# Spectral image mixing with two expert layers and a directional recurrent convolution

A Trainium2 kernel in raw Bass, and a series of changes to it. Each change is traced through the code, then its result is given.

The kernel keeps the whole image in the SBUF buffers `RA`, `RB`, `RCD` and `RE` and reuses them from phase to phase. It normalises, transforms along width and height, mixes the frequencies in eight chunks and transforms back; an expert layer, four directional sweeps of a row convolution and a second expert layer follow. The tensor engine's products and transposes go through the eight banks of `PS`, and the scalar and vector engines share the work of draining them. The sync and GpSimd queues move weights, rows and columns, and GpSimd also squares some groups and adds part of the convolution output. Every order between engines is an explicit semaphore count.

## The inputs

The reference program's inputs, by name, type and shape:

~~~text
x: float32 [8, 32, 64, 64]
L0_conv_w1_real: float32 [32, 32, 32, 32]
L0_conv_w1_imag: float32 [32, 32, 32, 32]
L0_conv_w2_real: float32 [32, 32, 32, 32]
L0_conv_w2_imag: float32 [32, 32, 32, 32]
L0_ffn_gate_w: float32 [16, 32]
L0_ffn_gate_b: float32 [16]
L0_ffn_weight1: float32 [16, 33, 128]
L0_ffn_weight2: float32 [16, 129, 32]
L1_conv_w_d: float32 [32, 32, 9]
L1_conv_b_d: float32 [32]
L1_conv_w_u: float32 [32, 32, 9]
L1_conv_b_u: float32 [32]
L1_conv_w_r: float32 [32, 32, 9]
L1_conv_b_r: float32 [32]
L1_conv_w_l: float32 [32, 32, 9]
L1_conv_b_l: float32 [32]
L1_ffn_gate_w: float32 [16, 32]
L1_ffn_gate_b: float32 [16]
L1_ffn_weight1: float32 [16, 33, 128]
L1_ffn_weight2: float32 [16, 129, 32]
~~~

## The kernel

This version passes the check below. Parts that the changes do not touch are left out, as marked.

~~~python
from contextlib import ExitStack
import numpy as np
import concourse.bass as bass
from concourse import mybir
B, C, H, W = 8, 32, 64, 64
P = 128
BL, BH = P // C, B * C // P
TOK = H * W
KY = W // 2
NE, NHID = 16, 128
Q = 4
HO = H // Q
TAPS = 9
NT = TOK // P
BANK = 512
NW = 4
WRUN = W // NW
KYC = 4
NCH = KY // KYC
X8 = H // 2 // Q
WCOLS = 2 * X8 * KYC * 2 * C
NF = BH * TOK
LN_C_EPS, LN_T_EPS = (1e-6, 1e-6), 1e-5
MASKED = -3.0e38
F32 = mybir.dt.float32
BF16 = mybir.dt.bfloat16
ALU = mybir.AluOpType
ACT = mybir.ActivationFunctionType
AX_X = mybir.AxisListType.X
def build_kernel(nc, x_in, dft, wspec, conv_w, conv_b, gate_w, gate_b, w1, w2, b2, own, out):
    with ExitStack() as ctx:
        def sb(name, shape, dt=F32):
            return ctx.enter_context(nc.sbuf_tensor(name, shape, dt))
        def sem(name):
            return ctx.enter_context(nc.semaphore(name))
        RA, RB, RCD = sb("RA", [P, NF]), sb("RB", [P, NF]), sb("RCD", [P, 2 * NF])
        RC, RD = RCD[:, 0:NF], RCD[:, NF:2 * NF]
        RE = sb("RE", [P, 3 * WCOLS])
        PS = ctx.enter_context(nc.psum_tensor("PS", [P, 8, BANK], F32))
# ... lines 40 to 85 left out
        s_rt, s_rr = sem("rsum_turned"), sem("rsum_row_copied")
        s_rb, s_rp = sem("rsum_spread"), sem("rsum_rep_copied")
        s_pl, s_pc = sem("pooled_full"), sem("pooled_copied")
        s_h, s_g = sem("hidden_full"), sem("gelu_done")
        s_o, s_ob = sem("experts_full"), sem("experts_biased")
        s_ot, s_os = sem("experts_turned"), sem("experts_spread")
        s_sc, s_ad = sem("scatter_full"), sem("scatter_added")
        s_ff, s_fd = sem("follower_full"), sem("follower_drained")
        s_st, s_cv = sem("state_ready"), sem("conv_ready")
        s_row, s_arc = sem("row_fetched"), sem("row_archived")
        s_ph = [sem(f"columns_in{j}") for j in range(Q)]
        s_php = [sem(f"columns_in_pool{j}") for j in range(Q)]
        s_co = [sem(f"conv_out{i}") for i in range(NW)]
        s_cop = sem("conv_out_pool")
        s_x3, s_x3d, s_out = sem("conv_added_pool"), sem("conv_added_dve"), sem("stored")
        N_SET, N_PAR = 6, 7
        def blk(region, n):
            return region[:, n * P:(n + 1) * P]
        def banks(b0, nb):
            return PS[:, b0:b0 + nb, :].rearrange("p k c -> p (k c)")
        XB = RB[:, :].rearrange("p (s x z r q b) -> p s x z r q b", s=2, x=X8, z=2 * KYC, r=2, q=Q)
        Z = RCD[:, :].rearrange("p (c x w n) -> p c x w n", c=NCH, x=X8, w=2)
        V = RA[:, :].rearrange("p (c x a r n) -> p c x a r n", c=NCH, x=X8, a=2, r=2)
        V_of_b = RA[:, :].rearrange("p (c m b) -> p c m b", c=NCH, b=B)
        WR = RE[:, :].rearrange("p (s a x y n) -> p s a x y n", s=3, a=2, x=X8, y=KYC)
        imtmp = RE[:, 0:2 * 1024].rearrange("p (s n) -> p s n", s=2)
        square = RE[:, 2 * WCOLS:3 * WCOLS].rearrange("p (s n) -> p s n", s=2)
        LT = RD[:, 0:TOK].rearrange("p (t h n) -> p t h n", h=BH, t=NT)
        L = (RB[:, 0:TOK], RC[:, 0:TOK])
        L2, E = RD[:, 0:TOK], RD[:, TOK:2 * TOK]
        WTOK = RE[:, 0:WCOLS].rearrange("p (t n) -> p t n", t=NT)
        XW = RD.rearrange("p (i b o v) -> p i b o v", i=Q, b=B, o=HO)
        XV = RE[:, 0:NF].rearrange("p (j b o v) -> p j b o v", j=Q, b=B, o=HO)
        XF = RB[:, :].rearrange("p (v j b o) -> p (v j) b o", v=HO, j=Q, b=B)
        CO = RD.rearrange("p (k i w t o) -> p k i w t o", k=NW, i=Q, w=WRUN, t=BH)
        X3 = RA[:, :].rearrange("p (k t i w o) -> p k t i w o", k=NW, t=BH, i=Q, w=WRUN)
        rowb = RE[:, NF:NF + 4 * P].rearrange("p (s b v) -> p s b v", s=4, b=B)
        def by_run(ap, k):
            return ap.rearrange("p (o i w) -> p i w o", o=HO, i=Q)[:, :, W - WRUN * (k + 1):W - WRUN * k, :]
        G_T1 = 0
        G_LT = (8, 12)
        LN0, EX0 = (0, 16), (8, 24)
        POOL_GROUPS = (1, 3, 5)
        LNS, EXS = (0, 13), (8, 21)
        def slot(j):
            return banks(2 * (j % 4), 2)
        def wait_drained(eng, j):
            eng.wait_ge(s_da, j // 2 + 1)
            if j >= 1:
                eng.wait_ge(s_dd, (j + 1) // 2)
        def wait_one_drained(eng, j):
            eng.wait_ge(s_dd if j % 2 else s_da, j // 2 + 1)
        def turn_slot(g):
            return banks(2 * (g % 2), 2)
        def dft_slot(g):
            return banks(4 + 2 * (g % 2), 2)
        def f1_pairs(g, i):
            o = RC.rearrange("p (t k r h) -> p t h r k", t=BH, k=KY, r=2)[:, g // 4, 16 * (g % 4):16 * (g % 4) + 16]
            return [(o, i.rearrange("p (h r k) -> p h r k", r=2, k=KY))]
        def t1_pairs(j):
            g = j - G_T1
            return [(RA[:, 1024 * g:1024 * g + 1024], slot(j))]
        def xb_pairs(c, bh):
            pairs = []
            for bl in range(BL):
                for q in range(Q):
                    i = PS[C * bl:C * bl + C, 2 * (c % 2) + bh, :].rearrange("p (z q r x) -> p q z r x", q=Q, r=2, x=X8)
                    o = XB[C * q:C * q + C, c % 2, :, :, :, q, bh * BL + bl].rearrange("p x z r -> p z r x")
                    pairs.append((o, i[:, q]))
            return pairs
        def z_bank(c, k):
            return RCD[:, 2048 * c + BANK * k:2048 * c + BANK * (k + 1)]
        def t2_pairs(c):
            pairs = []
            for bh in range(BH):
                o = RB[:, :].rearrange("p (t k b o) -> p t b k o", t=BH, k=KY, b=BL)[:, bh, :, KYC * c:KYC * c + KYC]
                i = turn_slot(c)[:, BANK * bh:BANK * (bh + 1)].rearrange("p (b y o) -> p b y o", b=BL, y=KYC)
                pairs.append((o, i))
            return pairs
        def if2_pairs(g):
            o = RD.rearrange("p (t h r k) -> p t k r h", t=BH, h=H, r=2)[:, g % 2, 8 * (g // 2):8 * (g // 2) + 8]
            return [(o, dft_slot(g).rearrange("p (k r h) -> p k r h", k=8, r=2))]
        def t3_pairs(g):
            return [(RB[:, 1024 * g:1024 * g + 1024], turn_slot(g))]
        def xw_pairs(g, i):
            i = i.rearrange("p (b o i v) -> p i b o v", b=BL, o=4, i=Q)
            return [(XW[:, k, :, 4 * (g % 4):4 * (g % 4) + 4, :].rearrange("p (b t) o v -> p t b o v", t=BH)[:, g // 4],
                     i[:, k]) for k in range(Q)]
        def ln_slot(g):
            return banks(2 * (g % 4), 2)
        def lt_pair(l, j):
            g = j - G_LT[l]
            if l == 0:
                return L[0][:, 1024 * g:1024 * g + 1024], slot(j)
            return by_run(L[1], g), slot(j).rearrange("p (i w o) -> p i w o", i=Q, w=WRUN)
        def part(x, l, g):
            if l == 0:
                return x[:, 1024 * g:1024 * g + 1024]
            return x.rearrange("p (h w) -> p h w", w=W)[:, :, W - WRUN * (g + 1):W - WRUN * g]
        CW = (E, RC[:, TOK:2 * TOK])
        def centred(l, g):
            return RB[:, 1024 * (7 - g):1024 * (8 - g)] if l else RA[:, 1024 * g:1024 * g + 1024]
        def row_count(s, t):
            return 127 * (s // 2) + 63 * (s % 2) + t + 1
        def row_at(image, s, q, u):
            if s % 2:
                q, u = HO - 1 - q, Q - 1 - u
            if image is XF:
                return XF[:, bass.ds(Q * q + u, 1)].rearrange("p a b o -> p (a b) o")
            qs = bass.ds(q, 1)
            if image is XW:
                return XW[:, u, :, qs, :].rearrange("p b o v -> p b (o v)")
            return XV[:, u, :, :, qs].rearrange("p b o v -> p b (o v)")
        SRC, DST = (XW, XW, XV, XF), (XW, XW, XF, XF)
        MOVED = (5, 5, 4, 2)
        def on_pool(n, m):
            return m == 3 or (m == 2 and n % 2 == 0)
        def wait_columns(eng, j):
            share = sum(on_pool(j, i) for i in range(Q))
            eng.wait_ge(s_ph[j], 16 * (Q * len(MOVED) - share))
            eng.wait_ge(s_php[j], 16 * share)
        def move_rows(eng, n, mine, sems):
            o1 = HO - sum(MOVED[:n])
            o0 = o1 - MOVED[n]
            eng.wait_ge(s_arc, 63 + 63 - Q * o0)
            for j in range(Q):
                for i in range(Q):
                    if mine(j, i):
                        eng.dma_start(XV[C * i:C * i + C, j, :, o0:o1, :],
                                      XW[C * j:C * j + C, i, :, o0:o1, :]).then_inc(sems[j], 16)
        def move_columns(eng, v0, v1, mine, done):
            k = NW - 1 - v0 // (HO // NW)
            w0 = Q * v0 % WRUN
            eng.wait_ge(s_arc, 3 * 63 + 63 - Q * v0)
            for i in range(Q):
                for bl in range(BL):
                    if mine(i, bl):
                        eng.dma_start(CO[C * bl:C * bl + C, k, i, w0:w0 + Q * (v1 - v0)],
                                      XF[C * i:C * i + C, Q * v0:Q * v1, BH * bl:BH * bl + BH, :]
                                      ).then_inc(done, 16)
        def add_conv(eng, k, bh, done):
            eng.tensor_tensor(X3[:, k, bh], CO[:, k, :, :, bh], by_run(RC[:, TOK * bh:TOK * (bh + 1)], k),
                              ALU.add).then_inc(done, 1)
        block = ctx.enter_context(nc.Block())
        @block.sync
        def _(sp):
            for g in range(8):
                sp.dma_start(RA[:, 1024 * g:1024 * g + 1024], x_in[:, 1024 * g:1024 * g + 1024]).then_inc(s_x[g], 16)
            for c in range(2):
                sp.dma_start(RE[:, WCOLS * c:WCOLS * (c + 1)], wspec[c]).then_inc(s_wc[c], 16)
            for o, i in ((conv_sb, conv_w), (convb_sb, conv_b), (gate_sb, gate_w), (gateb_sb, gate_b),
                         (w2_sb, w2), (b2_sb, b2), (own_sb, own)):
                sp.dma_start(o[:], i).then_inc(s_par, 16)
            sp.dma_start(w1_sb[:], w1[0]).then_inc(s_w1[0], 16)
            for c in range(2, NCH):
# ... lines 241 to 244 left out
                sp.dma_start(RE[:, WCOLS * (c % 3):WCOLS * (c % 3 + 1)], wspec[c]).then_inc(s_wc[c % 3], 16)
            sp.wait_ge(s_t0, NCH)
            sp.wait_ge(s_t1, NCH)
            sp.dma_start(RC, x_in).then_inc(s_xr, 16)
            sp.wait_ge(s_h, 1)
            sp.dma_start(w1_sb[:], w1[1]).then_inc(s_w1[1], 16)
# ... lines 251 to 256 left out
            for i in range(NW):
                sp.wait_ge(s_ad, 16 + 4 * (i + 1))
                sp.dma_start(out[:, 2048 * i:2048 * i + 2048], RA[:, 2048 * i:2048 * i + 2048]).then_inc(s_out, 16)
            sp.wait_ge(s_out, 16 * NW)
        @block.gpsimd
        def _(pool):
            pool.memset(RB[:, :], 0.0).then_inc(s_zero, 1)
            def squares(l):
                for g in POOL_GROUPS:
                    pool.wait_ge(s_xc, 8 * l + g + 1)
                    pool.wait_ge(s_sum, EX0[l] + g - 1)
                    xc = centred(l, g)
                    pool.tensor_tensor(square[:, 1, 0:1024], xc, xc, ALU.mult).then_inc(s_sqp, 1)
            squares(0)
            move_rows(pool, len(MOVED) - 1, on_pool, s_php)
            for k in range(NW - 1):
                pool.wait_ge(s_co[k], 16 * Q * BL)
                for bh in range(BH):
                    add_conv(pool, k, bh, s_x3)
# ... lines 276 to 278 left out
        def _(pe):
            def group(j, ins, rhs):
                for n, lhs in enumerate(ins):
                    if rhs is None:
                        m = pe.transpose(blk(slot(j), n), lhs, ident)
                    else:
                        m = pe.matmul(blk(slot(j), n), lhs, rhs, start=True, stop=True)
                m.then_inc(s_full, 1)
            def norm_tokens(ln, src, follow):
                def centre_group(g):
                    if ln == 0:
                        pe.wait_ge(s_x[g], 16)
                    else:
                        pe.wait_ge(s_ad, min(14 + g, 16))
                    if g >= 4:
                        pe.wait_ge(s_fd, 8 * ln + g - 3)
                    for n in range(8):
                        m = pe.matmul(blk(ln_slot(g), n), src(g, n), centre, start=True, stop=True)
                    m.then_inc(s_cen, 1)
                for g in range(4):
                    centre_group(g)
                for g in range(8):
                    pe.wait_ge(s_nrm, 8 * ln + g + 1)
                    follow(g).then_inc(s_ff, 1)
                    if 1 <= g < 5:
                        centre_group(g + 3)
            def keep_warm(bank, n):
                for _ in range(n):
                    pe.matmul(PS[:, bank, 0:P], warm[:, :], warm[:, :], start=True, stop=True)
            pe.wait_ge(s_set, N_SET)
            keep_warm(7, 24)
            pe.wait_ge(s_dft, 16)
            def dft_w(g):
                for n in range(8):
                    m = pe.matmul(blk(ln_slot(g), n), blk(RD, 8 * g + n), fwd_w, start=True, stop=True)
                return m
            norm_tokens(0, lambda g, n: blk(RA, 8 * g + n), dft_w)
            for g in range(8):
                if g < 4:
                    pe.wait_ge(s_fd, 8)
                else:
                    wait_one_drained(pe, G_T1 + g - 4)
                group(G_T1 + g, [blk(RC, 8 * g + n) for n in range(8)], None)
            def spectrum(c):
                if c == 0:
                    wait_drained(pe, G_T1 + 7)
                if c >= 2:
                    pe.wait_ge(s_xbd, c - 1)
                    pe.wait_ge(s_xba, c - 1)
                for bh in range(BH):
                    for y in range(KYC):
                        m = pe.matmul(blk(PS[:, 2 * (c % 2) + bh, :], y), blk(RA, bh * KY + c * KYC + y), fwd_h,
                                      start=True, stop=True)
                m.then_inc(s_f2, 1)
            def mix(c):
                pe.wait_ge(s_xbd, c + 1)
                pe.wait_ge(s_xba, c + 1)
                pe.wait_ge(s_wc[c % 3], 16 * (c // 3 + 1))
                for k in range(4):
                    if c >= 1:
                        pe.wait_ge(s_md if k < 2 else s_ma, 2 * (c - 1) + k % 2 + 1)
                    for n in range(8):
                        x, y = divmod(8 * k + n, KYC)
                        for a in range(2):
                            o = PS[64 * a:64 * a + 64, 4 + k, :].rearrange("p (x w y o) -> p x y w o", x=2, w=2, y=KYC)
                            m = pe.matmul(o[:, x % 2, y],
                                          XB[:, c % 2, x, 2 * y + a].rearrange("p r q b -> p (r q b)"),
                                          WR[:, c % 3, a, x, y, :], start=True, stop=True)
                    m.then_inc(s_mix, 1)
            spectrum(0)
            for c in range(NCH):
                if c + 1 < NCH:
                    spectrum(c + 1)
                mix(c)
            for c in range(NCH):
                if c == 0:
                    pe.wait_ge(s_xbd, NCH)
                    pe.wait_ge(s_xba, NCH)
                pe.wait_ge(s_md, 2 * NCH if c else 2)
                pe.wait_ge(s_ma, 2 * NCH if c else 2)
                if c >= 2:
                    pe.wait_ge(s_comb, c - 1)
                    pe.wait_ge(s_tmp, c - 1)
                for w, s in ((0, s_t0), (1, s_t1)):
                    for x in range(X8):
                        m = pe.transpose(blk(banks(4 * (c % 2) + 2 * w, 2), x), Z[:, c, x, w], ident)
                    m.then_inc(s, 1)
            pe.wait_ge(s_comb, NCH)
            pe.wait_ge(s_tmp, NCH)
            def turn(g, ins):
                for n, lhs in enumerate(ins):
                    m = pe.transpose(blk(turn_slot(g), n), lhs, ident)
                m.then_inc(s_tf, 1)
            def turn_spectrum(c):
                if c >= 2:
                    pe.wait_ge(s_td, c - 1)
                turn(c, [V_of_b[:, c, :, b] for b in range(B)])
            def dft_h(g):
                pe.wait_ge(s_td, 2 * (g // 2) + 2)
                if g >= 2:
                    pe.wait_ge(s_dr, g - 1)
                for n in range(8):
                    m = pe.matmul(blk(dft_slot(g), n), blk(RB, KY * (g % 2) + 8 * (g // 2) + n), inv_h,
                                  start=True, stop=True)
                m.then_inc(s_df, 1)
            for c in range(4):
                turn_spectrum(c)
            for g in range(8):
                dft_h(g)
                if g % 2 and g < 5:
                    turn_spectrum(g + 3)
                    turn_spectrum(g + 4)
            def turn_image(g):
                if g == 0:
                    pe.wait_ge(s_dr, 7)
                if g == 4:
                    pe.wait_ge(s_dr, 8)
                pe.wait_ge(s_td, 8 + max(g - 1, 0))
                turn(g, [blk(RD, 8 * g + n) for n in range(8)])
            def dft_w_back(g):
                pe.wait_ge(s_td, 8 + g + 1)
                if g < 2:
                    pe.wait_ge(s_dr, 7 + g)
                else:
                    pe.wait_ge(s_res, g - 1)
                for n in range(8):
                    m = pe.matmul(blk(dft_slot(g), n), blk(RB, 8 * g + n), inv_w, start=True, stop=True)
                m.then_inc(s_if1, 1)
            turn_image(0)
            turn_image(1)
            for g in range(8):
                dft_w_back(g)
                if g + 2 < 8:
                    turn_image(g + 2)
            pe.wait_ge(s_res, 8)
            pe.wait_ge(s_par, 16 * N_PAR)
            for l in range(2):
                m = pe.matmul(PS[:, l, 0:BL * NE], centre, gate_sb[:, l, :], start=True, stop=True)
            m.then_inc(s_gp, 1)
            def experts(l):
                pe.wait_ge(s_gpc, 3)
                if l == 1:
                    pe.wait_ge(s_st, row_count(3, H - 1))
                for g in range(8):
                    if l == 1:
                        if g < 6:
                            pe.wait_ge(s_x3, 2 * (g // 2) + 2)
                        else:
                            pe.wait_ge(s_x3d, 2)
                    if g >= 2:
# ... lines 429 to 442 left out
                pe.wait_ge(s_rs, l + 1)
                pe.transpose(PS[0:1, 6, 0:P], rsum[:, :], ident).then_inc(s_rt, 1)
                def pool_tokens(g):
                    pe.wait_ge(s_wtd, 4 * l + g + 1)
                    for t in range(8 * g, 8 * g + 8):
                        for bh in range(BH):
                            m = pe.matmul(PS[:, 4 + bh, 0:P], blk(centred(l, 2 * (t // 8) + bh), t % 8), WTOK[:, t, :],
                                          start=(t == 0), stop=(t == NT - 1))
                    return m
                for g in range(4):
                    pe.wait_ge(s_ord if l else s_msk, g + 1)
                    if g >= 2:
                        pe.wait_ge(s_wtd, 4 * l + g - 1)
                    for n in range(8):
                        m = pe.transpose(blk(banks(2 * (g % 2), 2), n), blk(CW[l], 8 * g + n), ident)
                    m.then_inc(s_wt, 1)
                    if g == 1:
                        pe.wait_ge(s_rr, l + 1)
                        pe.matmul(PS[0:C, 7, 0:P], ones[:, :], rs_row[:, :], start=True, stop=True).then_inc(s_rb, 1)
                    if g >= 1:
                        pool_tokens(g - 1)
                pool_tokens(3).then_inc(s_pl, 1)
                keep_warm(3, 16)
                pe.wait_ge(s_pc, l + 1)
                pe.wait_ge(s_w1[l], 16)
# ... lines 468 to 477 left out
                pe.transpose(PS[:, 4, 0:C], eout[:, :, :].rearrange("p b e -> p (b e)"),
                             ident[0:C, 0:C]).then_inc(s_ot, 1)
                keep_warm(3, 10)
                pe.wait_ge(s_os, l + 1)
                for k in range(16):
                    if k >= 4:
                        pe.wait_ge(s_ad, 16 * l + k - 3)
                    if l == 0:
                        bh, ch = divmod(k, 8)
# ... lines 487 to 489 left out
                    pe.matmul(PS[:, 4 + k % 4, :], espread[:, BL * bh:BL * bh + BL, :].rearrange("p b o -> p (b o)"), rhs,
                              start=True, stop=True).then_inc(s_sc, 1)
            experts(0)
            def turn_rows(g):
                for n in range(8):
                    bl, hb = divmod(n, 2)
                    m = pe.transpose(blk(ln_slot(g), n), blk(RA, 8 * g + BL * hb + bl), ident)
                return m
            norm_tokens(1, lambda g, n: RC[:, 1024 * g + BANK * (n // Q) + n % Q:1024 * g + BANK * (n // Q + 1):Q],
                        turn_rows)
            pe.wait_ge(s_fd, 16)
            for s in range(4):
                def step(q, u):
                    pe.wait_ge(s_st, row_count(s, Q * q + u - 1))
                    for d in range(3):
                        m = pe.matmul(PS[:, u % 2, 0:P].rearrange("p (b v) -> p b v", b=B), conv_sb[:, s, d, :],
                                      state[:, (u + 1 + s) % 2, :, d:d + HO], start=(d == 0), stop=(d == 2))
                    m.then_inc(s_cv, 1)
                    for _ in range(4):
                        pe.matmul(PS[:, 2, 0:P], warm[:, :], warm[:, :], start=True, stop=True)
# ... lines 510 to 516 left out
        def _(act):
            act.dma_start(dft_sb[:], dft).then_inc(s_dft, 16)
            def root(n, first, width, eps):
                act.wait_ge(s_sum, n + 1)
                act.activation(std[:, first:first + width], sums[:, first:first + width], ACT.Sqrt, bias=eps,
                               scale=1.0 / C).then_inc(s_std, 1)
            def norm_tokens(ln, pairs):
                def drain_follower(g):
                    act.wait_ge(s_ff, 8 * ln + g + 1)
                    for o, i in pairs(g, ln_slot(g)):
                        m = act.copy(o, i)
                    m.then_inc(s_fd, 1)
                for g in range(8):
                    if g == 4:
                        drain_follower(0)
                    if g >= 4:
                        drain_follower(g - 3)
                    act.wait_ge(s_cen, 8 * ln + g + 1)
                    if LN0[ln] + g >= 2:
                        act.wait_ge(s_sum, LN0[ln] + g - 1)
                    act.activation(square[:, g % 2, 0:1024], ln_slot(g), ACT.Square).then_inc(s_sq, 1)
                    if g >= 1:
                        root(LN0[ln] + g - 1, 32 * (g - 1), 32, eps_sb[:, 0:1])
                root(LN0[ln] + 7, 224, 32, eps_sb[:, 0:1])
                for g in range(5, 8):
                    drain_follower(g)
            def drain(j, pairs):
                act.wait_ge(s_full, j + 1)
                for o, i in pairs(j):
                    m = act.copy(o, i)
                m.then_inc(s_da, 1)
            act.wait_ge(s_set, N_SET)
            norm_tokens(0, f1_pairs)
            for j in range(G_T1, G_T1 + 8, 2):
                drain(j, t1_pairs)
            def spread(c):
                act.wait_ge(s_f2, c + 1)
                if c == 0:
                    act.wait_ge(s_zero, 1)
                if c >= 2:
                    act.wait_ge(s_mix, 4 * (c - 1))
                for o, i in xb_pairs(c, 1):
                    m = act.copy(o, i)
                m.then_inc(s_xba, 1)
            spread(0)
            for c in range(NCH):
                if c + 1 < NCH:
                    spread(c + 1)
                for k in (2, 3):
                    act.wait_ge(s_mix, 4 * c + k + 1)
                    act.copy(z_bank(c, k), PS[:, 4 + k, :]).then_inc(s_ma, 1)
            for c in range(NCH):
                act.wait_ge(s_t1, c + 1)
                if c >= 2:
                    act.wait_ge(s_comb, c - 1)
                act.copy(imtmp[:, c % 2, :], banks(4 * (c % 2) + 2, 2)).then_inc(s_tmp, 1)
            for first, pairs in ((0, t2_pairs), (8, t3_pairs)):
                for g in range(8):
# ... lines 575 to 578 left out
            def experts(l):
                for g in range(8):
                    act.wait_ge(s_pr, 8 * l + g + 1)
                    xc = PS[:, 4 * (g % 2):4 * (g % 2) + 4, 0:384].rearrange("p k (j n) -> p k j n", j=2)[:, :, :, 0:P]
                    t0, bh = 8 * (g // 2), g % 2
                    raw = PS[:, 4 * (g % 2):4 * (g % 2) + 4, 0:384].rearrange("p k (j n) -> p k j n", j=2)[:, :, :, P:]
                    act.copy(LT[:, t0:t0 + 8, bh, :].rearrange("p (k j) n -> p k j n", j=2), raw)
                    if g not in POOL_GROUPS:
                        act.wait_ge(s_sum, EX0[l] + g - 1)
                        act.activation(square[:, g % 2, 0:1024].rearrange("p (k j n) -> p k j n", k=4, j=2), xc,
                                       ACT.Square).then_inc(s_sq, 1)
                    act.copy(centred(l, g).rearrange("p (k j n) -> p k j n", k=4, j=2), xc).then_inc(s_xc, 1)
                    if g >= 1:
                        root(EX0[l] + g - 1, 32 * (g - 1), 32, eps_sb[:, 1:2])
                root(EX0[l] + 7, 224, 32, eps_sb[:, 1:2])
                for j in range(G_LT[l], G_LT[l] + 4):
                    act.wait_ge(s_full, j + 1)
                    o, i = lt_pair(l, j)
                    act.activation(o, i, ACT.Identity, bias=gateb_sb[:, l:l + 1]).then_inc(s_ld, 1)
                act.wait_ge(s_nm, l + 1)
                act.activation(E, L[l], ACT.Exp, bias=negmax[:, :], accum_out=expsum[:, :]).then_inc(s_exp, 1)
                if l == 1:
                    for k in range(NW):
                        act.wait_ge(s_msk, 4 + k + 1)
                        act.copy(CW[1][:, 1024 * k:1024 * k + 1024].rearrange("p (i w o) -> p i w o", i=Q, w=WRUN),
                                 by_run(E, k)).then_inc(s_ord, 1)
                act.wait_ge(s_rt, l + 1)
                act.copy(rs_row[:, :], PS[0:1, 6, 0:P]).then_inc(s_rr, 1)
                act.wait_ge(s_rb, l + 1)
                act.copy(rs_rep[:, :], PS[0:C, 7, 0:P]).then_inc(s_rp, 1)
                act.wait_ge(s_h, l + 1)
                act.activation(hid[:, :, :].rearrange("p e b -> p (e b)"), PS[:, 6, 0:P], ACT.Gelu).then_inc(s_g, 1)
            act.wait_ge(s_par, 16 * N_PAR)
            experts(0)
            norm_tokens(1, xw_pairs)
            for s in range(4):
                def fetch(s, q, u):
                    act.activation(rowb[:, u], row_at(SRC[s], s, q, u), ACT.Identity,
                                   bias=convb_sb[:, s:s + 1]).then_inc(s_row, 1)
                def archive(q, u):
                    act.copy(row_at(DST[s], s, q, u), state[:, (u + s) % 2, :, 1:1 + HO]).then_inc(s_arc, 1)
                def step(q, u):
                    act.wait_ge(s_st, row_count(s, Q * q + u))
                    fetch(s, q + (u + 1) // Q, (u + 1) % Q)
                    archive(q, u)
                if s == 0:
                    act.wait_ge(s_fd, 16)
                    fetch(s, 0, 1)
                elif s == 2:
# ... lines 628 to 647 left out
        def _(dve):
# ... lines 649 to 654 left out
            def norm_tokens(ln):
                def total(g):
                    dve.wait_ge(s_sq, LNS[ln] + g + 1)
                    dve.tensor_reduce(sums[:, 32 * g:32 * g + 32],
                                      square[:, g % 2, 0:1024].rearrange("p (a c) -> p a c", c=C), AX_X,
                                      ALU.add).then_inc(s_sum, 1)
                total(0)
                for g in range(8):
                    if g < 7:
                        total(g + 1)
                    r = rstd[:, 32 * g:32 * g + 32]
                    dve.wait_ge(s_std, LN0[ln] + g + 1)
                    dve.reciprocal(r, std[:, 32 * g:32 * g + 32]).then_inc(s_rec, 1)
                    dve.wait_ge(s_rec, LN0[ln] + g + 1)
                    if ln == 0:
                        m = dve.tensor_tensor(RD[:, 1024 * g:1024 * g + 1024].rearrange("p (a c) -> p a c", c=C),
                                              ln_slot(g).rearrange("p (a c) -> p a c", c=C),
                                              r.unsqueeze(2).to_broadcast([P, 32, C]), ALU.mult)
                    else:
                        for hb in range(2):
                            k = slice(BANK * hb, BANK * (hb + 1))
                            m = dve.tensor_tensor(
                                RA[:, 1024 * g:1024 * g + 1024][:, k].rearrange("p (b j c) -> p j b c", b=BL, j=Q),
                                ln_slot(g)[:, k].rearrange("p (j b c) -> p j b c", b=BL, j=Q),
                                r[:, 16 * hb:16 * hb + 16].rearrange("p (j b) -> p j b", b=BL).unsqueeze(3)
                                .to_broadcast([P, Q, BL, C]), ALU.mult)
                    m.then_inc(s_nrm, 1)
            def drain(j, pairs):
                dve.wait_ge(s_full, j + 1)
                for o, i in pairs(j):
                    m = dve.tensor_copy(o, i)
                m.then_inc(s_dd, 1)
            norm_tokens(0)
            for j in range(G_T1 + 1, G_T1 + 8, 2):
                drain(j, t1_pairs)
            def spread(c):
                dve.wait_ge(s_f2, c + 1)
                if c == 0:
                    dve.wait_ge(s_zero, 1)
                if c >= 2:
                    dve.wait_ge(s_mix, 4 * (c - 1))
                for o, i in xb_pairs(c, 0):
                    m = dve.tensor_copy(o, i)
                m.then_inc(s_xbd, 1)
            spread(0)
            for c in range(NCH):
                if c + 1 < NCH:
                    spread(c + 1)
                for k in (0, 1):
                    dve.wait_ge(s_mix, 4 * c + k + 1)
                    dve.tensor_copy(z_bank(c, k), PS[:, 4 + k, :]).then_inc(s_md, 1)
            for c in range(NCH):
                dve.wait_ge(s_t0, c + 1)
                dve.wait_ge(s_tmp, c + 1)
                by_re = banks(4 * (c % 2), 2).rearrange("p (x a r n) -> p x a r n", x=X8, a=2, r=2)
                by_im = imtmp[:, c % 2, :].rearrange("p (x a r n) -> p x a r n", x=X8, a=2, r=2)
                dve.tensor_tensor(V[:, c, :, :, 0, :], by_re[:, :, :, 0, :], by_im[:, :, :, 1, :], ALU.subtract)
                dve.tensor_tensor(V[:, c, :, :, 1, :], by_re[:, :, :, 1, :], by_im[:, :, :, 0, :],
                                  ALU.add).then_inc(s_comb, 1)
            for g in range(8):
                dve.wait_ge(s_df, g + 1)
                for o, i in if2_pairs(g):
                    m = dve.tensor_copy(o, i)
                m.then_inc(s_dr, 1)
            dve.wait_ge(s_xr, 16)
            for g in range(8):
                dve.wait_ge(s_if1, g + 1)
                x1 = RC[:, 1024 * g:1024 * g + 1024]
                dve.tensor_tensor(x1, dft_slot(g), x1, ALU.add).then_inc(s_res, 1)
            dve.wait_ge(s_par, 16 * N_PAR)
            dve.tensor_scalar(negb_sb[:, :], convb_sb[:, :], -1.0, None, ALU.mult).then_inc(s_gpc, 1)
            dve.tensor_copy(proj[:, :, 0:P], centre.unsqueeze(1).to_broadcast([P, 2, P])).then_inc(s_gpc, 1)
            dve.wait_ge(s_gp, 1)
            dve.tensor_copy(proj[:, :, P:], PS[:, 0:2, 0:BL * NE]).then_inc(s_gpc, 1)
            def experts(l):
                def total(g):
                    if g in POOL_GROUPS:
                        dve.wait_ge(s_sqp, 3 * l + g // 2 + 1)
                    else:
                        dve.wait_ge(s_sq, EXS[l] + (g + 1) // 2 + 1)
                    dve.tensor_reduce(sums[:, 32 * g:32 * g + 32],
                                      square[:, g % 2, 0:1024].rearrange("p (a c) -> p a c", c=C), AX_X,
                                      ALU.add).then_inc(s_sum, 1)
                def scale(g):
                    t0, bh = 8 * (g // 2), g % 2
                    r = rstd[:, :].rearrange("p (t h b) -> p h t b", h=BH, b=BL)[:, bh, t0:t0 + 8, :]
                    dve.wait_ge(s_std, EX0[l] + g + 1)
                    dve.reciprocal(r, std[:, 32 * g:32 * g + 32].rearrange("p (t b) -> p t b", b=BL)
                                   ).then_inc(s_rec, 1)
                    dve.wait_ge(s_rec, EX0[l] + g + 1)
                    lt = LT[:, t0:t0 + 8, bh, :].rearrange("p t (b e) -> p t b e", e=NE)
                    dve.tensor_tensor(lt, lt, r.unsqueeze(3).to_broadcast([P, 8, BL, NE]), ALU.mult).then_inc(s_lg, 1)
                total(0)
                for g in range(8):
# ... lines 749 to 751 left out
                    if l == 1 and g == 3:
                        share = sum(on_pool(i, bl) for i in range(Q) for bl in range(BL))
                        dve.wait_ge(s_cop, 16 * share)
                        dve.wait_ge(s_co[NW - 1], 16 * (2 * Q * BL - share))
                        for bh in range(BH):
                            add_conv(dve, NW - 1, bh, s_x3d)
                for g in range(4):
                    dve.wait_ge(s_ld, 4 * l + g + 1)
                    dve.max(cand[:, 8 * g:8 * g + 8], part(L[l], l, g)).then_inc(s_pm, 1)
                dve.wait_ge(s_pm, 4 * l + 4)
                dve.max(top8[:, :], cand[:, :]).then_inc(s_mx, 1)
                dve.wait_ge(s_mx, l + 1)
                dve.tensor_scalar(negmax[:, :], top8[:, 0:1], -1.0, None, ALU.mult).then_inc(s_nm, 1)
                dve.match_replace(L2, top8[:, :], L[l], MASKED).then_inc(s_rep, 1)
                dve.wait_ge(s_exp, l + 1)
                dve.reciprocal(rsum[:, :], expsum[:, :]).then_inc(s_rs, 1)
                dve.wait_ge(s_rep, l + 1)
                for g in range(4):
                    left, chosen = (part(x, l, g) for x in (L2, E))
                    dve.scalar_tensor_tensor(out=chosen, in0=left, scalar=MASKED / 2, in1=chosen,
                                             op0=ALU.is_le, op1=ALU.mult).then_inc(s_msk, 1)
                for g in range(4):
                    dve.wait_ge(s_wt, 4 * l + g + 1)
                    dve.tensor_tensor(WTOK[:, 8 * g:8 * g + 8, :].rearrange("p t (b e) -> p (t b) e", e=NE),
                                      banks(2 * (g % 2), 2).rearrange("p (a e) -> p a e", e=NE),
                                      rstd[:, 64 * g:64 * g + 64].unsqueeze(2).to_broadcast([P, 64, NE]),
                                      ALU.mult).then_inc(s_wtd, 1)
                dve.wait_ge(s_pl, l + 1)
                dve.wait_ge(s_rp, l + 1)
                for b in range(B):
                    bh, bl = divmod(b, BL)
                    m = dve.tensor_tensor(pooled[0:C, b, :], PS[C * bl:C * bl + C, 4 + bh, NE * b:NE * b + NE],
                                          rs_rep[:, NE * b:NE * b + NE], ALU.mult)
                m.then_inc(s_pc, 1)
                dve.wait_ge(s_o, l + 1)
                dve.tensor_tensor(eout[:, :, :].rearrange("p b e -> p e b"),
                                  PS[0:C, 7, 0:P].rearrange("p (e b) -> p e b", b=B),
                                  b2_sb[:, l, :].unsqueeze(2).to_broadcast([C, NE, B]), ALU.add).then_inc(s_ob, 1)
                dve.wait_ge(s_ot, l + 1)
                dve.scalar_tensor_tensor(out=espread[:, :, :],
                                         in0=PS[:, 4, 0:C].unsqueeze(1).to_broadcast([P, B, C]),
                                         scalar=rsum[:, :], in1=own_sb[:, :].unsqueeze(2).to_broadcast([P, B, C]),
                                         op0=ALU.mult, op1=ALU.mult).then_inc(s_os, 1)
                for k in range(16):
                    dve.wait_ge(s_sc, 16 * l + k + 1)
                    if l == 0:
                        x2 = RC[:, BANK * k:BANK * (k + 1)]
                        dve.tensor_tensor(x2, PS[:, 4 + k % 4, :], x2, ALU.add).then_inc(s_ad, 1)
                    else:
                        run, half, bh = k // 4, k // 2 % 2, k % 2
                        x4 = RA[:, 2048 * run + 1024 * bh + BANK * half:2048 * run + 1024 * bh + BANK * (half + 1)]
                        dve.tensor_tensor(x4, PS[:, 4 + k % 4, :], x4, ALU.add).then_inc(s_ad, 1)
            experts(0)
            norm_tokens(1)
            for s in range(4):
                if s % 2 == 0:
                    if s == 0:
                        dve.wait_ge(s_fd, 16)
                    else:
                        wait_columns(dve, 0)
                    dve.tensor_copy(state[:, 0, :, 1:1 + HO], row_at(SRC[s], s, 0, 0)).then_inc(s_st, 1)
                def step(q, u):
                    dve.wait_ge(s_cv, 63 * s + Q * q + u)
                    dve.wait_ge(s_row, 63 * s + Q * q + u)
                    dve.scalar_tensor_tensor(out=state[:, (u + s) % 2, :, 1:1 + HO],
                                             in0=PS[:, u % 2, 0:P].rearrange("p (b v) -> p b v", b=B),
                                             scalar=negb_sb[:, s:s + 1], in1=rowb[:, u],
                                             op0=ALU.max, op1=ALU.add).then_inc(s_st, 1)
                for u in range(1, Q):
                    step(0, u)
# ... lines 822 to 844 left out
def banded(w):
    m = np.zeros((Q, C, 3, Q, C), w.dtype)
    for d in range(3):
        for i in range(Q):
            for j in range(Q):
                k = Q * (d - 1) + i - j + TAPS // 2
                if 0 <= k < TAPS:
                    m[i, :, d, j, :] = w[:, :, k].T
    return m.reshape(P, 3, P)
def kernel(**inputs):
# ... lines 855 to 861 left out
    conv_b = np.stack([np.tile(a[f"L1_conv_b_{s}"], Q) for s in "durl"], 1)
# ... lines 863 to 866 left out
    gate_b = np.stack([np.tile(a[f"L{l}_ffn_gate_b"], B) for l in range(2)], 1)
# ... lines 868 to 875 left out
    args = [nc.dram_tensor(k, v.shape, F32, kind="ExternalInput").ap() for k, v in arrays.items()]
    args.append(nc.dram_tensor("out", (P, NF), F32, kind="ExternalOutput").ap())
# ... lines 878 to 883 left out
~~~

## The check

Each version is built for the chip and then run in the instruction-level simulator with its race detector on. The run must end, and the outputs must be finite and agree with the reference within bounds. A version can fail by a data race (a PSUM bank conflict among them), a semaphore race, a deadlock, NaN or inf, wrong values, a read of memory that it has not written, or a refusal by the build. The simulator fills memory that was never written with NaN and refuses most reads of bytes that still belong to an earlier tile.

## Change 1, to the kernel above

~~~diff
--- before.py
+++ after.py
@@ -313,10 +313,15 @@
                     m = pe.matmul(blk(ln_slot(g), n), blk(RD, 8 * g + n), fwd_w, start=True, stop=True)
                 return m
             norm_tokens(0, lambda g, n: blk(RA, 8 * g + n), dft_w)
+            pe.wait_ge(s_fd, 8)
+            pe.wait_ge(s_par, 16 * N_PAR)
+            for l in range(2):
+                m = pe.matmul(PS[:, 6 + l, 0:BL * NE], centre, gate_sb[:, l, :], start=True, stop=True)
+            m.then_inc(s_gp, 1)
             for g in range(8):
-                if g < 4:
-                    pe.wait_ge(s_fd, 8)
-                else:
+                if g == 3:
+                    pe.wait_ge(s_gpc, 1)
+                if g >= 4:
                     wait_one_drained(pe, G_T1 + g - 4)
                 group(G_T1 + g, [blk(RC, 8 * g + n) for n in range(8)], None)
             def spectrum(c):
@@ -410,13 +415,10 @@
                 dft_w_back(g)
                 if g + 2 < 8:
                     turn_image(g + 2)
-            pe.wait_ge(s_res, 8)
-            pe.wait_ge(s_par, 16 * N_PAR)
-            for l in range(2):
-                m = pe.matmul(PS[:, l, 0:BL * NE], centre, gate_sb[:, l, :], start=True, stop=True)
-            m.then_inc(s_gp, 1)
             def experts(l):
-                pe.wait_ge(s_gpc, 3)
+                if l == 0:
+                    pe.wait_ge(s_gpc, 3)
+                    pe.wait_ge(s_res, 8)
                 if l == 1:
                     pe.wait_ge(s_st, row_count(3, H - 1))
                 for g in range(8):
@@ -685,6 +687,8 @@
                     m = dve.tensor_copy(o, i)
                 m.then_inc(s_dd, 1)
             norm_tokens(0)
+            dve.wait_ge(s_gp, 1)
+            dve.tensor_copy(proj[:, :, P:], PS[:, 6:8, 0:BL * NE]).then_inc(s_gpc, 1)
             for j in range(G_T1 + 1, G_T1 + 8, 2):
                 drain(j, t1_pairs)
             def spread(c):
@@ -703,6 +707,8 @@
                 for k in (0, 1):
                     dve.wait_ge(s_mix, 4 * c + k + 1)
                     dve.tensor_copy(z_bank(c, k), PS[:, 4 + k, :]).then_inc(s_md, 1)
+            dve.tensor_scalar(negb_sb[:, :], convb_sb[:, :], -1.0, None, ALU.mult).then_inc(s_gpc, 1)
+            dve.tensor_copy(proj[:, :, 0:P], centre.unsqueeze(1).to_broadcast([P, 2, P])).then_inc(s_gpc, 1)
             for c in range(NCH):
                 dve.wait_ge(s_t0, c + 1)
                 dve.wait_ge(s_tmp, c + 1)
@@ -721,11 +727,6 @@
                 dve.wait_ge(s_if1, g + 1)
                 x1 = RC[:, 1024 * g:1024 * g + 1024]
                 dve.tensor_tensor(x1, dft_slot(g), x1, ALU.add).then_inc(s_res, 1)
-            dve.wait_ge(s_par, 16 * N_PAR)
-            dve.tensor_scalar(negb_sb[:, :], convb_sb[:, :], -1.0, None, ALU.mult).then_inc(s_gpc, 1)
-            dve.tensor_copy(proj[:, :, 0:P], centre.unsqueeze(1).to_broadcast([P, 2, P])).then_inc(s_gpc, 1)
-            dve.wait_ge(s_gp, 1)
-            dve.tensor_copy(proj[:, :, P:], PS[:, 0:2, 0:BL * NE]).then_inc(s_gpc, 1)
             def experts(l):
                 def total(g):
                     if g in POOL_GROUPS:
~~~

The change moves the gate matmuls and the building of `proj` and `negb_sb` from after the inverse transform to earlier points, using banks 6 and 7 of `PS`. Two things are to be checked: whether the copy into `proj` has read banks 6 and 7 before `group` writes them again, and whether `convb_sb` and `gate_sb` are known to have landed before each is read.

After `norm_tokens(0, ...)` the tensor engine waits for `s_fd` at 8, when every follower has been drained from its `ln_slot`, so the gate matmuls may write banks 6 and 7. Their `s_gp` increment releases the copy from `PS[:, 6:8, 0:BL * NE]`. That copy makes the first of three `s_gpc` increments: the other two stand after the `z_bank` loop, and the Trainium skill's page "PSUM — Partial Sum Buffer" states that the vector engine's queue is strict FIFO. `slot(0)` to `slot(2)` are banks 0 to 5, and `slot(3)` is banks 6 and 7. At `g == 3` the engine waits for `s_gpc` at 1, so the copy has read both banks. The copy stands behind `norm_tokens(0)` and waits for `s_gp`, raised before the first `group`, so no circle forms.

Seven loads raise `s_par` by 16 each, and `pe.wait_ge(s_par, 16 * N_PAR)` asks for all 112 before `gate_sb` is read. The vector engine reads `convb_sb` after its `s_gp` wait, which those 112 precede. `experts(0)` still waits for `s_gpc` at 3, which counts both parts of `proj`.

Verdict: it passes the check.

Result: the version passed the check.

## Change 2, on top of change 1

~~~diff
--- before.py
+++ after.py
@@ -326,6 +326,8 @@
                 group(G_T1 + g, [blk(RC, 8 * g + n) for n in range(8)], None)
             def spectrum(c):
                 if c == 0:
+                    wait_one_drained(pe, G_T1 + 4)
+                    keep_warm(0, 20)
                     wait_drained(pe, G_T1 + 7)
                 if c >= 2:
                     pe.wait_ge(s_xbd, c - 1)
@@ -354,6 +356,8 @@
             for c in range(NCH):
                 if c + 1 < NCH:
                     spectrum(c + 1)
+                if c == 0:
+                    keep_warm(7, 30)
                 mix(c)
             for c in range(NCH):
                 if c == 0:
@@ -415,10 +419,13 @@
                 dft_w_back(g)
                 if g + 2 < 8:
                     turn_image(g + 2)
+            pe.wait_ge(s_res, 8)
+            pe.wait_ge(s_par, 16 * N_PAR)
+            for l in range(2):
+                m = pe.matmul(PS[:, l, 0:BL * NE], centre, gate_sb[:, l, :], start=True, stop=True)
+            m.then_inc(s_gp, 1)
             def experts(l):
-                if l == 0:
-                    pe.wait_ge(s_gpc, 3)
-                    pe.wait_ge(s_res, 8)
+                pe.wait_ge(s_gpc, 3)
                 if l == 1:
                     pe.wait_ge(s_st, row_count(3, H - 1))
                 for g in range(8):
~~~

The change adds two `keep_warm` runs around `spectrum` and issues the gate matmuls and the `s_res` wait again before `experts`. Two things are to be checked: whether banks 0 and 7 hold no undrained turn output when `keep_warm` writes them, and whether the second gate matmuls into banks 0 and 1 and the second `s_gp` increment leave `proj` and every wait correct.

`slot(4)` is `banks(0, 2)`, and `wait_one_drained(pe, G_T1 + 4)` takes the even branch: `s_da` at 3. The scalar engine drains `j` = 0, 2, 4, 6, so its third increment follows the read of bank 0, and `keep_warm(0, 20)` overwrites drained data. Bank 7 belongs to `slot(7)`. `wait_drained(pe, G_T1 + 7)` asks for `s_da` at 4 and `s_dd` at 4, all eight drains, before `keep_warm(7, 30)`. `spectrum(0)` and `mix(0)` rewrite these banks with `start=True`.

The last turn into banks 0 and 1 is `turn_image(6)`. `t3_pairs(6)` moves it into the `RB` columns that `dft_w_back(6)` reads after `s_td` at 15, so the second gate matmuls meet no pending reader. They raise `s_gp` to 2, while `dve.wait_ge(s_gp, 1)` was met by the first increment and took `proj` from banks 6 and 7. The second product changes neither `proj` nor `s_gpc`, whose three increments come from the vector engine. `pe.wait_ge(s_res, 8)` now stands before these matmuls, hence still before `experts(0)`.

Verdict: it passes the check.

Result: the version passed the check.

## Change 3, on top of change 1

~~~diff
--- before.py
+++ after.py
@@ -361,20 +361,19 @@
                     pe.wait_ge(s_xba, NCH)
                 pe.wait_ge(s_md, 2 * NCH if c else 2)
                 pe.wait_ge(s_ma, 2 * NCH if c else 2)
-                if c >= 2:
-                    pe.wait_ge(s_comb, c - 1)
-                    pe.wait_ge(s_tmp, c - 1)
-                for w, s in ((0, s_t0), (1, s_t1)):
+                for w, full, read in ((1, s_t1, s_tmp), (0, s_t0, s_comb)):
+                    if c >= 2:
+                        pe.wait_ge(read, c - 1)
                     for x in range(X8):
                         m = pe.transpose(blk(banks(4 * (c % 2) + 2 * w, 2), x), Z[:, c, x, w], ident)
-                    m.then_inc(s, 1)
-            pe.wait_ge(s_comb, NCH)
-            pe.wait_ge(s_tmp, NCH)
+                    m.then_inc(full, 1)
+            pe.wait_ge(s_tmp, NCH - 1)
             def turn(g, ins):
                 for n, lhs in enumerate(ins):
                     m = pe.transpose(blk(turn_slot(g), n), lhs, ident)
                 m.then_inc(s_tf, 1)
             def turn_spectrum(c):
+                pe.wait_ge(s_comb, max(c + 1, NCH - 1))
                 if c >= 2:
                     pe.wait_ge(s_td, c - 1)
                 turn(c, [V_of_b[:, c, :, b] for b in range(B)])
@@ -388,6 +387,8 @@
                 m.then_inc(s_df, 1)
             for c in range(4):
                 turn_spectrum(c)
+            pe.wait_ge(s_comb, NCH)
+            pe.wait_ge(s_tmp, NCH)
             for g in range(8):
                 dft_h(g)
                 if g % 2 and g < 5:
@@ -418,6 +419,8 @@
             def experts(l):
                 if l == 0:
                     pe.wait_ge(s_gpc, 3)
+                    pe.wait_ge(s_res, 6)
+                    keep_warm(0, 16)
                     pe.wait_ge(s_res, 8)
                 if l == 1:
                     pe.wait_ge(s_st, row_count(3, H - 1))
@@ -458,6 +461,8 @@
                     for n in range(8):
                         m = pe.transpose(blk(banks(2 * (g % 2), 2), n), blk(CW[l], 8 * g + n), ident)
                     m.then_inc(s_wt, 1)
+                    if g < 2:
+                        keep_warm(7, 14)
                     if g == 1:
                         pe.wait_ge(s_rr, l + 1)
                         pe.matmul(PS[0:C, 7, 0:P], ones[:, :], rs_row[:, :], start=True, stop=True).then_inc(s_rb, 1)
@@ -767,16 +772,29 @@
                 dve.wait_ge(s_exp, l + 1)
                 dve.reciprocal(rsum[:, :], expsum[:, :]).then_inc(s_rs, 1)
                 dve.wait_ge(s_rep, l + 1)
-                for g in range(4):
+                def mask(g):
                     left, chosen = (part(x, l, g) for x in (L2, E))
                     dve.scalar_tensor_tensor(out=chosen, in0=left, scalar=MASKED / 2, in1=chosen,
                                              op0=ALU.is_le, op1=ALU.mult).then_inc(s_msk, 1)
-                for g in range(4):
+                def weigh(g):
                     dve.wait_ge(s_wt, 4 * l + g + 1)
                     dve.tensor_tensor(WTOK[:, 8 * g:8 * g + 8, :].rearrange("p t (b e) -> p (t b) e", e=NE),
                                       banks(2 * (g % 2), 2).rearrange("p (a e) -> p a e", e=NE),
                                       rstd[:, 64 * g:64 * g + 64].unsqueeze(2).to_broadcast([P, 64, NE]),
                                       ALU.mult).then_inc(s_wtd, 1)
+                mask(0)
+                mask(1)
+                if l == 1:
+                    mask(2)
+                    mask(3)
+                weigh(0)
+                if l == 0:
+                    mask(2)
+                weigh(1)
+                if l == 0:
+                    mask(3)
+                weigh(2)
+                weigh(3)
                 dve.wait_ge(s_pl, l + 1)
                 dve.wait_ge(s_rp, l + 1)
                 for b in range(B):
~~~

The change reorders the transposes of `Z`, lets `turn_spectrum` start on narrower `s_comb` and `s_tmp` waits, adds `keep_warm` runs, and interleaves `mask` with `weigh`. Two things are to be checked: whether `V[:, c]` is complete and the `turn_slot` banks are free when each `turn_spectrum(c)` runs, and whether the new order of `s_msk` and `s_wtd` increments satisfies every wait without a cycle.

Chunk `c` of `Z` is turned into banks `4 * (c % 2)` and up, so chunk 6 uses banks 0 to 3 and chunk 7 banks 4 to 7. In that loop each pair of banks waits at `c - 1` for its one reader, `s_tmp` for `w` 1 and `s_comb` for `w` 0. `s_tmp` at 7 means that the scalar engine has read banks 2 and 3 of chunk 6. `s_comb` at 7, the least that `max(c + 1, NCH - 1)` gives, means that the vector engine has read banks 0 and 1. These are the two `turn_slot` pairs. `s_comb` at `c + 1` follows the second write of `V[:, c]`, and `dft_h` takes banks 4 to 7 after both counts reach 8.

For `l` 0, turns 0 and 1 need masks 0 and 1, turn 2 needs mask 2 and `weigh(0)`, and turn 3 needs mask 3 and `weigh(1)`. Each is issued before the `weigh(g)` that waits for that turn's `s_wt`. For `l` 1 all four masks come first, so the four `s_ord` copies and then `s_rr` can follow. Bank 7's logits were read before the first mask, through the `s_ld` waits, and bank 0's last turn before `dft_w_back(6)` passed `s_td` at 15, so the `keep_warm` runs disturb no reader.

Verdict: it passes the check.

Result: the version passed the check.

## Change 4, on top of change 3

~~~diff
--- before.py
+++ after.py
@@ -122,7 +122,6 @@
         rowb = RE[:, NF:NF + 4 * P].rearrange("p (s b v) -> p s b v", s=4, b=B)
         def by_run(ap, k):
             return ap.rearrange("p (o i w) -> p i w o", o=HO, i=Q)[:, :, W - WRUN * (k + 1):W - WRUN * k, :]
-        G_T1 = 0
         G_LT = (8, 12)
         LN0, EX0 = (0, 16), (8, 24)
         POOL_GROUPS = (1, 3, 5)
@@ -142,9 +141,13 @@
         def f1_pairs(g, i):
             o = RC.rearrange("p (t k r h) -> p t h r k", t=BH, k=KY, r=2)[:, g // 4, 16 * (g % 4):16 * (g % 4) + 16]
             return [(o, i.rearrange("p (h r k) -> p h r k", r=2, k=KY))]
-        def t1_pairs(j):
-            g = j - G_T1
-            return [(RA[:, 1024 * g:1024 * g + 1024], slot(j))]
+        def t1_slot(k):
+            return banks(4 + 2 * (k % 2), 2)
+        def t1_group(k):
+            return 4 * (k % 2) + k // 2
+        def t1_pairs(k):
+            g = t1_group(k)
+            return [(RA[:, 1024 * g:1024 * g + 1024], t1_slot(k))]
         def xb_pairs(c, bh):
             pairs = []
             for bl in range(BL):
@@ -316,17 +319,20 @@
             pe.wait_ge(s_fd, 8)
             pe.wait_ge(s_par, 16 * N_PAR)
             for l in range(2):
-                m = pe.matmul(PS[:, 6 + l, 0:BL * NE], centre, gate_sb[:, l, :], start=True, stop=True)
+                m = pe.matmul(PS[:, l, 0:BL * NE], centre, gate_sb[:, l, :], start=True, stop=True)
             m.then_inc(s_gp, 1)
-            for g in range(8):
-                if g == 3:
+            def turn_w(k):
+                if k >= 2:
+                    wait_one_drained(pe, k - 2)
+                for n in range(8):
+                    m = pe.transpose(blk(t1_slot(k), n), blk(RC, 8 * t1_group(k) + n), ident)
+                m.then_inc(s_full, 1)
+            for k in range(4):
+                turn_w(k)
+            def spectrum(c):
+                wait_drained(pe, 2 * (c // 2) + 1)
+                if c == 0:
                     pe.wait_ge(s_gpc, 1)
-                if g >= 4:
-                    wait_one_drained(pe, G_T1 + g - 4)
-                group(G_T1 + g, [blk(RC, 8 * g + n) for n in range(8)], None)
-            def spectrum(c):
-                if c == 0:
-                    wait_drained(pe, G_T1 + 7)
                 if c >= 2:
                     pe.wait_ge(s_xbd, c - 1)
                     pe.wait_ge(s_xba, c - 1)
@@ -351,7 +357,13 @@
                                           WR[:, c % 3, a, x, y, :], start=True, stop=True)
                     m.then_inc(s_mix, 1)
             spectrum(0)
-            for c in range(NCH):
+            spectrum(1)
+            for k in range(4, 8):
+                turn_w(k)
+            wait_drained(pe, 7)
+            keep_warm(7, 8)
+            mix(0)
+            for c in range(1, NCH):
                 if c + 1 < NCH:
                     spectrum(c + 1)
                 mix(c)
@@ -554,8 +566,8 @@
                 m.then_inc(s_da, 1)
             act.wait_ge(s_set, N_SET)
             norm_tokens(0, f1_pairs)
-            for j in range(G_T1, G_T1 + 8, 2):
-                drain(j, t1_pairs)
+            for k in (0, 2):
+                drain(k, t1_pairs)
             def spread(c):
                 act.wait_ge(s_f2, c + 1)
                 if c == 0:
@@ -566,6 +578,8 @@
                     m = act.copy(o, i)
                 m.then_inc(s_xba, 1)
             spread(0)
+            for k in (4, 6):
+                drain(k, t1_pairs)
             for c in range(NCH):
                 if c + 1 < NCH:
                     spread(c + 1)
@@ -693,9 +707,9 @@
                 m.then_inc(s_dd, 1)
             norm_tokens(0)
             dve.wait_ge(s_gp, 1)
-            dve.tensor_copy(proj[:, :, P:], PS[:, 6:8, 0:BL * NE]).then_inc(s_gpc, 1)
-            for j in range(G_T1 + 1, G_T1 + 8, 2):
-                drain(j, t1_pairs)
+            dve.tensor_copy(proj[:, :, P:], PS[:, 0:2, 0:BL * NE]).then_inc(s_gpc, 1)
+            for k in (1, 3):
+                drain(k, t1_pairs)
             def spread(c):
                 dve.wait_ge(s_f2, c + 1)
                 if c == 0:
@@ -706,6 +720,8 @@
                     m = dve.tensor_copy(o, i)
                 m.then_inc(s_xbd, 1)
             spread(0)
+            for k in (5, 7):
+                drain(k, t1_pairs)
             for c in range(NCH):
                 if c + 1 < NCH:
                     spread(c + 1)
~~~

The change turns the width spectrum through banks 4 to 7 in a new group order, with `spectrum(0)` and `spectrum(1)` issued halfway. Two things are to be checked: whether `wait_drained` in `spectrum(c)` covers every `RA` group it reads under `t1_group`, and whether the interleaved drains, `spread(0)` and `turn_w` waits can all be met in each engine's order.

`spectrum(c)` reads blocks `bh * KY + c * KYC + y` of `RA`, which lie in groups `c // 2` and `4 + c // 2`. `t1_group` gives these groups to `k` = `2 * (c // 2)` and the next `k`. `wait_drained(pe, 2 * (c // 2) + 1)` asks `s_da` and `s_dd` for `c // 2 + 1` each. The scalar engine drains `k` = 0, 2, 4, 6 and the vector engine 1, 3, 5, 7, so those two drains and the earlier ones are covered. Banks 0 and 1 hold the gate product until `s_gpc` reaches 1, which `spectrum(0)` awaits.

On the tensor engine, `turn_w(2)` and `turn_w(3)` need the first drain of each side. `spectrum(0)` needs the same drains, and its `s_f2` releases both `spread(0)` calls. `turn_w(4)` and `turn_w(5)` need drains 2 and 3, which precede `spread(0)`. `turn_w(6)` and `turn_w(7)` need drains 4 and 5, which follow it and need `s_full` at 5 and 6, raised by then. `wait_drained(pe, 7)` then frees banks 4 to 7 for `keep_warm(7, 8)` and `mix(0)`, and `RC` has been read in full before a `z_bank` copy overwrites it.

Verdict: it passes the check.

Result: the version passed the check.

## Change 5, on top of change 3

~~~diff
--- before.py
+++ after.py
@@ -326,6 +326,8 @@
                 group(G_T1 + g, [blk(RC, 8 * g + n) for n in range(8)], None)
             def spectrum(c):
                 if c == 0:
+                    wait_one_drained(pe, G_T1 + 4)
+                    keep_warm(0, 20)
                     wait_drained(pe, G_T1 + 7)
                 if c >= 2:
                     pe.wait_ge(s_xbd, c - 1)
@@ -354,6 +356,8 @@
             for c in range(NCH):
                 if c + 1 < NCH:
                     spectrum(c + 1)
+                if c == 0:
+                    keep_warm(7, 30)
                 mix(c)
             for c in range(NCH):
                 if c == 0:
@@ -416,12 +420,13 @@
                 dft_w_back(g)
                 if g + 2 < 8:
                     turn_image(g + 2)
+            pe.wait_ge(s_res, 8)
+            pe.wait_ge(s_par, 16 * N_PAR)
+            for l in range(2):
+                m = pe.matmul(PS[:, l, 0:BL * NE], centre, gate_sb[:, l, :], start=True, stop=True)
+            m.then_inc(s_gp, 1)
             def experts(l):
-                if l == 0:
-                    pe.wait_ge(s_gpc, 3)
-                    pe.wait_ge(s_res, 6)
-                    keep_warm(0, 16)
-                    pe.wait_ge(s_res, 8)
+                pe.wait_ge(s_gpc, 3)
                 if l == 1:
                     pe.wait_ge(s_st, row_count(3, H - 1))
                 for g in range(8):
~~~

The change adds `keep_warm` runs around `spectrum`, repeats the gate matmuls before `experts`, and drops the `keep_warm` run at the start of `experts(0)`. Two things are to be checked: whether banks 0 and 1 have no pending reader when the repeated gate matmuls write them, and whether `s_gpc` at 3 still means that `proj` is complete when `experts` uses it.

`turn_slot(6)` is banks 0 and 1, and `turn_image(6)` is the last turn into them. `t3_pairs(6)` carries it into `RB[:, 6144:7168]`, which `dft_w_back(6)` reads after waiting for `s_td` at 15. The tensor engine passed that wait before the repeated gate matmuls, so no reader of banks 0 and 1 is pending. `pe.wait_ge(s_res, 8)` before them also finishes the residual reads of banks 4 to 7 ahead of `experts(0)`.

`s_gpc` has three increments, all on the vector engine: the copy from `PS[:, 6:8, 0:BL * NE]`, then `negb_sb`, then the copy of `centre`. Its queue is in order, so 3 means that both parts of `proj` are written. The repeated product raises `s_gp` to 2, and `dve.wait_ge(s_gp, 1)` was already met by the first.

The earlier runs hold too. `s_da` at 3 covers `slot(4)` before `keep_warm(0, 20)`. `wait_drained(pe, G_T1 + 7)` asks for 4 and 4, which covers `slot(7)` before `keep_warm(7, 30)`. Later matmuls rewrite both banks with `start=True`.

Verdict: it passes the check.

Result: the version passed the check.

## Change 6, to the kernel above

~~~diff
--- before.py
+++ after.py
@@ -394,7 +394,7 @@
                 if g == 4:
                     pe.wait_ge(s_dr, 8)
                 pe.wait_ge(s_td, 8 + max(g - 1, 0))
-                turn(g, [blk(RD, 8 * g + n) for n in range(8)])
+                turn(g, [blk(RA, 8 * g + n) for n in range(8)])
             def dft_w_back(g):
                 pe.wait_ge(s_td, 8 + g + 1)
                 if g < 2:
~~~

The change makes `turn_image` transpose blocks of `RA` where it transposed blocks of `RD`. Two things are to be checked: whether `RA` holds the image that `dft_w_back` needs at that point, given where `if2_pairs` writes, and whether the `s_dr` and `s_td` waits order the writes of the blocks read before `turn_image` reads them.

`if2_pairs(g)` writes the result of the inverse height transform into `RD`, split as `(t h r k)`, so a block of 128 columns of `RD` holds two image rows of 64 real and imaginary width coefficients. `dft_w_back` multiplies the turned blocks by `inv_w`, which expects that split. `RA` was last written through `V` by the two `tensor_tensor` calls per chunk; `blk(RA, 8 * g + n)` is `V[:, g, n]`, the mixed spectrum still waiting for the height transform. `turn_spectrum` already consumed it as input to `dft_h`. The line now turns that spectrum a second time, and the finished work in `RD` is dropped.

The `s_dr` waits at 7 and 8 order the writes of `RD`, which `turn_image` no longer reads. The writes of `RA` are ordered as well, by `pe.wait_ge(s_comb, NCH)` ahead of the first turn, so the reads are race-free and every byte is written. In `turn_image`, `s_td` guards only the turn slots.

The data flow alone is wrong: `dft_w_back` transforms the wrong tensor, and `dve.tensor_tensor(x1, dft_slot(g), x1, ALU.add)` adds it to the residual `x1`. The output is finite but disagrees with the reference.

Verdict: it gives wrong values.

Result: the version gave wrong values.

~~~text
output 0 (8, 32, 64, 64): relative error 1.068e-01 (under 2e-2 is asked for); farthest at (2, 5, 34, 1): 26.49399185180664 for 8.934589385986328
~~~

## Change 7, on top of change 1

~~~diff
--- before.py
+++ after.py
@@ -326,6 +326,8 @@
                 group(G_T1 + g, [blk(RC, 8 * g + n) for n in range(8)], None)
             def spectrum(c):
                 if c == 0:
+                    wait_one_drained(pe, G_T1 + 4)
+                    keep_warm(0, 20)
                     wait_drained(pe, G_T1 + 7)
                 if c >= 2:
                     pe.wait_ge(s_xbd, c - 1)
@@ -354,6 +356,8 @@
             for c in range(NCH):
                 if c + 1 < NCH:
                     spectrum(c + 1)
+                if c == 0:
+                    keep_warm(7, 30)
                 mix(c)
             for c in range(NCH):
                 if c == 0:
@@ -418,6 +422,8 @@
             def experts(l):
                 if l == 0:
                     pe.wait_ge(s_gpc, 3)
+                    pe.wait_ge(s_res, 6)
+                    keep_warm(0, 16)
                     pe.wait_ge(s_res, 8)
                 if l == 1:
                     pe.wait_ge(s_st, row_count(3, H - 1))
~~~

The change adds `keep_warm` runs on bank 0 before `spectrum(0)`, on bank 7 before `mix(0)`, and on bank 0 before `experts(0)`. Two things are to be checked: whether the last `turn_slot` data in bank 0 has been drained when the run after `s_res` reaches 6 begins, and whether `slot(4)` and `slot(7)` are drained before the two earlier runs.

`turn_slot(g)` alternates between banks 0 and 1 and banks 2 and 3, so the last turn in bank 0 is `turn_image(6)`. `dft_w_back(6)` reads `RB[:, 6144:7168]`, which `t3_pairs(6)` fills from that slot, and it waits for `s_td` at 15 first. The tensor engine has passed this wait before it enters `experts(0)`, so bank 0 is drained whatever `s_res` says. With `s_res` at 6 the additions of groups 6 and 7 may still run, but they read `dft_slot` banks 4 to 7, which `keep_warm(0, 16)` does not touch. `pe.wait_ge(s_res, 8)` follows before the expert matmuls.

`slot(4)` is banks 0 and 1; `wait_one_drained(pe, G_T1 + 4)` asks for `s_da` at 3, the scalar engine's third drain, which is `j` = 4. `slot(7)` is banks 6 and 7; `wait_drained(pe, G_T1 + 7)` asks for `s_dd` at 4, the vector engine's drain of `j` = 7. Both counts are met before `keep_warm(0, 20)` and `keep_warm(7, 30)` respectively. `spectrum(0)` and `mix(0)` then rewrite banks 0 and 7 with `start=True`, in order on the same engine.

Verdict: it passes the check.

Result: the version passed the check.
